# A change to a kernel

A Trainium2 kernel in raw Bass. Each change is traced through the code before it is run; then its result is given, and at the end why.

## The inputs

From the reference program:

~~~python
kernel_name = 'mk_gnn_preln_d1_gnn_r8_42dbf4'
_drawn_inputs = setup_inputs
def setup_inputs(seed: int=0):
    np.random.seed(seed)
    _w = jnp.asarray
    def _rec_inputs():
        import jax
        import jax.numpy as jnp
        _gk = jax.random.key(seed)
        x = -0.0003713 + 1 * jax.random.normal(jax.random.fold_in(_gk, 1), (12500, 128), jnp.float32)
        src = jax.random.randint(jax.random.fold_in(_gk, 2), (200000,), 0, 12500, jnp.int32)
        dst = jax.random.randint(jax.random.fold_in(_gk, 3), (200000,), 0, 12500, jnp.int32)
        _o = jnp.argsort(dst, stable=True)
        src = src[_o]
        dst = dst[_o]
        edge_weight = jax.random.uniform(jax.random.fold_in(_gk, 12), (200000,), jnp.float32, 0.0, 0.999999)
        return (x, src, dst, edge_weight)
    x, src, dst, edge_weight = _rec_inputs()
    def _L0_gnn_setup():
        import jax
        import jax.numpy as jnp
        import numpy as np
        N = 12500
        D = 128
        M = 200000
        TOPK = 16
        DECAY_LAMBDA = 1.0
        key = jax.random.key(seed)
        ks = jax.random.split(key, 7)
        scale = 1.0 / np.sqrt(D)
        return {'node_feats': jax.random.normal(ks[0], (N, D), jnp.float32), 'edge_index': jax.random.randint(ks[1], (2, M), 0, N, dtype=jnp.int64), 'edge_dt': jax.random.uniform(ks[2], (M,), jnp.float32), 'W_self': jax.random.normal(ks[3], (D, D), jnp.float32) * scale, 'W_msg': jax.random.normal(ks[4], (D, D), jnp.float32) * scale, 'W_Q': jax.random.normal(ks[5], (D, D), jnp.float32) * scale, 'W_K': jax.random.normal(ks[6], (D, D), jnp.float32) * scale}
    _L0_gnn_all = _L0_gnn_setup()
    _L0_gnn_in = {k: v for k, v in _L0_gnn_all.items() if k in ('W_self', 'W_msg', 'W_Q', 'W_K')}
    del _L0_gnn_all
    return {'x': x, 'src': src, 'dst': dst, 'edge_weight': edge_weight, 'L0_gnn_W_self': _L0_gnn_in['W_self'], 'L0_gnn_W_msg': _L0_gnn_in['W_msg'], 'L0_gnn_W_Q': _L0_gnn_in['W_Q'], 'L0_gnn_W_K': _L0_gnn_in['W_K']}
def setup_inputs(seed=0):
    import zlib
    import numpy as np
    out = dict(_drawn_inputs(seed))
    spreads = {}
    factors = {}
    for name, (base, spread) in spreads.items():
        noise = np.random.default_rng([zlib.crc32(name.encode()), seed]).standard_normal(out[name].shape)
        drawn = base * np.exp(spread * noise) if base else spread * noise
        out[name] = jnp.asarray(drawn.astype(out[name].dtype))
    for name, factor in factors.items():
        out[name] = (out[name] * factor).astype(out[name].dtype)
    return out
~~~

## The kernel

This version passes the check below. Parts that the changes do not touch are left out, as marked.

~~~python
import concourse.bass as bass
from concourse import mybir
from contextlib import ExitStack
class Line:
    def __init__(self, sem, names):
        self.sem, self.names = sem, names
        self.done = 0
    def mark(self, ins, b, name):
        at = b * len(self.names) + self.names.index(name)
        assert at == self.done, (b, name, self.done)
        self.done += 1
        ins.then_inc(self.sem, 1)
    def at(self, b, name):
        return b * len(self.names) + self.names.index(name) + 1
    def wait(self, eng, b, name):
        if b >= 0:
            eng.wait_ge(self.sem, self.at(b, name))
def gnn_kernel(nc, x, src, dst, ew, w_self, w_msg, w_q, w_k, out):
    f32, i32, bf16, i16 = mybir.dt.float32, mybir.dt.int32, mybir.dt.bfloat16, mybir.dt.int16
    ALU, ACT, AX = mybir.AluOpType, mybir.ActivationFunctionType, mybir.AxisListType
    N, D, M = 12500, 128, 200000
    NB, B = 125, 100
    T, TP, SLOT = 18, 18, 48
    DW = 3 * SLOT + 2
    CAP = T * 128
    RUN = 1600
    NR = M // RUN
    MP = M + CAP
    ROWS = 98
    SCALE = 1.0 / D ** 0.5
    NEG = -3.0e38
    TAKEN = -3.4e38
    LEAST = -2.0e38
    TINY = 1.0e-30
    EPS = 1e-5
    GG = [4, 4, 4, 2, 4]
    GQ = [4, 4, 4, 4, 2]
    OC = [0, 6, 12, 18]
    RED = [8, 10]
    GP = [5, 5, 4, 4]
    SURE = 16
    AHEAD = 4
    CH = [16, 16, 16, 14, 14, 12, 10]
    NCH = len(CH)
    C0 = [sum(CH[:c]) for c in range(NCH + 1)]
    RBC = 3
    CP = [4, 4, 4, 4, 4, 4, 3]
    H = nc.dram_tensor("H_table", [N, D], f32, kind="Internal").ap()
    D16 = nc.dram_tensor("D16_table", [1, MP], i16, kind="Internal").ap()
    META = nc.dram_tensor("META_table", [4, MP], f32, kind="Internal").ap()
    ctx = ExitStack()
    with ctx:
        def sb(name, shape, dt=f32):
            return ctx.enter_context(nc.sbuf_tensor(name, shape, dt))
        def pb(name):
            return ctx.enter_context(nc.psum_tensor(name, [128, 512], f32))
        def sem(name):
            return ctx.enter_context(nc.semaphore(name))
        iota = sb("iota", [128, 128])
        pidx = sb("pidx", [128, 1])
        ident = sb("ident", [128, 128])
        boff = sb("boff", [128, B])
        boffp = sb("boffp", [128, B])
        identb = sb("identb", [128, 128], bf16)
        thr = sb("thr", [128, 1])
        ones = sb("ones", [128, 1])
        wts = sb("wts", [128, 4, 128])
        A = sb("A", [128, 128])
        WsT = sb("WsT", [128, 128])
        WmT = sb("WmT", [128, 128])
        zc = sb("zc", [128, 1])
        epsc = sb("epsc", [128, 1])
        X = sb("X", [128, ROWS, 128])
        st6 = sb("st6", [128, ROWS, 6])
        mean = sb("mean", [128, ROWS])
        dif = sb("dif", [128, ROWS])
        var = sb("var", [128, ROWS])
        rstd = sb("rstd", [128, ROWS])
        nmr = sb("nmr", [128, ROWS])
        rawt = sb("rawi", [128, RUN + 1], i32)
        rawi = rawt[0:NR, :]
        rawd = sb("rawd", [NR, RUN + 1])
        ewtt = sb("ewt", [128, RUN])
        ewt = ewtt[0:NR, :]
        stt = sb("stt", [NR, RUN])
        carry = sb("carry", [NR, 1])
        cmask = sb("cmask", [NR, NR])
        ctmp = sb("ctmp", [NR, NR])
        pad = sb("pad", [4, CAP])
        pad16 = sb("pad16", [1, CAP], i16)
        dst16 = sb("dst16", [NR, RUN], i16)
        cnt1 = sb("cnt1", [128, 1])
        win = sb("win", [128, 1])
        wini = sb("wini", [128, 1], i32)
        cnt2 = sb("cnt2", [128, 1])
        rb = sb("rb", [128, 1])
        rbrow = sb("rbrow", [1, 128], i32)
        rbf = sb("rbf", [1, 128])
        alrow = sb("alrow", [1, 128], i32)
        alf = sb("alf", [1, 128])
        cprow = sb("cprow", [1, 128], i32)
        MR = [sb(f"MR{q}", [128, 128]) for q in range(2)]
        dec_ = [sb(f"dec{q}", [128, TP]) for q in range(3)]
        idx = [sb(f"idx{q}", [128, TP], i32) for q in range(3)]
        dB = [a[:, 0:T * 64].bitcast(i16) for a in (rawt, ewtt)]
        hb = [sb(f"hb{q}", [128, 128]) for q in range(2)]
        xb = [sb(f"xb{q}", [128, 128]) for q in range(2)]
        hT = [sb(f"hT{q}", [128, 128]) for q in range(5)]
        G3 = [sb(f"G3{q}", [128, 3, 128], bf16) for q in range(2)]
        Gr = sb("Gr", [128, 128])
        Et = [sb(f"E{q}", [128, T * 128]) for q in range(2)] + [
            X[:, a:a + T, :].rearrange("p t d -> p (t d)") for a in (26, 26 + T)]
        P = X[:, 26 + 2 * T:26 + 3 * T, :].rearrange("p t d -> p (t d)")
        junk = X[:, 26 + 3 * T:26 + 4 * T, :].rearrange("p t d -> p (t d)")
        OT = [sb(f"OT{q}", [128, T, 128], bf16) for q in range(3)]
        O = [sb(f"O{q}", [128, T * 128], bf16) for q in range(3)]
        D01 = [sb(f"D01{q}", [128, T, SLOT], bf16) for q in range(3)]
        Dm = sb("Dm", [128, T, DW], bf16)
        DmW = Dm[:, :, :].rearrange("p t c -> p (t c)").bitcast(f32).rearrange("p (t c) -> p t c", t=T)
        srct = sb("srct", [NR, RUN])
        dect = sb("dect", [NR, RUN])
        eid, neq, dec = Et[0][0:NR, 0:RUN], Et[1][0:NR, 0:RUN], dect[:, :]
        srcf = srct[:, :]
        srci = srcf.bitcast(i32)
        wrunt = sb("wrun", [128, RUN], i32)
        wjunkt = sb("wjunk", [128, RUN], bf16)
        wrun, wjunk = wrunt[:, :], wjunkt[:, :]
        s = sb("s", [128, TP])
        sd = [sb(f"sd{q}", [128, TP]) for q in range(2)]
        s2 = sb("s2", [128, TP, 2], bf16)
        s2w = s2[:, :, :].rearrange("p t k -> p (t k)").bitcast(f32)
        sr = sb("sr", [128, TP])
        w = sb("w", [128, TP])
        dx = sb("dx", [128, TP])
        ed = sb("ed", [128, TP])
        ge = sb("ge", [128, TP])
        gr = sb("gr", [128, TP])
        DEG = sb("DEG", [128, B])
        CNT = sb("CNT", [128, B])
        pen = sb("pen", [128, SLOT])
        Sm = sb("Sm", [128, SLOT])
        S2 = sb("S2", [128, SLOT])
        over = sb("over", [128, SLOT])
        v8 = sb("v8", [128, 16])
        neg = sb("neg", [128, 1])
        ex = sb("ex", [128, SLOT])
        wk = sb("wk", [128, SLOT])
        den = sb("den", [128, 1])
        rden = sb("rden", [128, 1])
        V = sb("V", [128, 3])
        Vr = sb("Vr", [128, 3])
        V3 = sb("V3", [128, 3, 3], bf16)
        we = sb("we", [128, TP, 3])
        Us = sb("Us", [128, 128])
        ob = [sb(f"ob{q}", [128, 128]) for q in range(2)]
        def weighted(b):
            return P if b < B - 1 else junk
        hot = X[:, 16, 0:B]
        hrow = X[0:1, 17:21, :].rearrange("p a b -> p (a b)")
        hgap, hnone, hlost = (X[0:1, k, :] for k in (21, 22, 23))
        hint = sb("hint", [1, B + 1], i32)
        bcol = sb("bcol", [128, 1])
        FM = sb("FM", [128, 4])
        fidx = sb("fidx", [128, 1], i32)
        fdl = sb("fdl", [128, 1])
        fs = sb("fs", [128, 2])
        tie = sb("tie", [128, 4])
        FE, FOT, FO, GF, DG, FW, FP, UA, EQ, KP, CU = (X[:, k, :] for k in range(11))
        C1, C2 = X[:, 12:14, :].rearrange("p a b -> p (a b)"), X[:, 14:16, :].rearrange("p a b -> p (a b)")
        FC = 16 + 128
        pAW = pb("pAW")
        pA, pW = pAW[:, 0:128], pAW[:, 128:128 + 9 * T].rearrange("p (t i v) -> p t i v", i=3, v=3)
        pBC = pb("pBC")
        pB, pC = pBC[:, 0:128], pBC[:, 128:256]
        pG = [pb(f"pG{g}") for g in range(3)]
        pS = pb("pS")
        pHM, pL = pS[:, 160:160 + TP], pS[:, 192:192 + TP]
        pU = pb("pU")
        pO = pU[:, 128:256]
        pT = pb("pT")
        def gx(g):
            return pG[g][:, :] if g < 3 else pS[:, 256:512] if g == 3 else pT[:, :]
        s_x = [sem(f"s_x{c}") for c in range(NCH)]
        s_w = sem("s_w")
        s_dst = sem("s_dst")
        s_src = sem("s_src")
        s_ew = sem("s_ew")
        s_io = sem("s_io")
        s_v = sem("s_v")
        s_a = sem("s_a")
        s_p = sem("s_p")
        s_run = sem("s_run")
        s_ht = sem("s_ht")
        s_mt = sem("s_mt")
        s_mr = [sem(f"s_mr{q}") for q in range(2)]
        s_db = [sem(f"s_db{q}") for q in range(2)]
        s_hb = [sem(f"s_hb{q}") for q in range(2)]
        s_xb = [sem(f"s_xb{q}") for q in range(2)]
        s_st = [sem(f"s_st{q}") for q in range(2)]
        s_g = sem("s_g")
        s_er = sem("s_er")
        s_gp = [sem(f"s_gp{k}") for k in range(AHEAD)]
        s_relay = sem("s_relay")
        s_fl = sem("s_fl")
        s_fg = sem("s_fg")
        s_tick = sem("s_tick")
        SEL = ["deg", "pen", "Shm", "Sl", "Sm", "m8a", "top", "mr1", "m8b", "thr", "cnt", "rec", "Vh", "Vr", "Vm", "Vl"]
        VM = Line(sem("VM"), [f"s{g}" for g in range(5)] + ["r0", "r1", "sd", "sh", "sr", "sm", "sl", "sw", "D"])
        VW = Line(sem("VW"), SEL + ["we", "dx", "ge", "gr", "w"])
        VF = Line(sem("VF"), ["fin"])
        VA = Line(sem("VA"), ["idx", "dec", "D01"])
        VB = Line(sem("VB"), ["Gr", "Gl"])
        VO = Line(sem("VO"), ["O0", "O1", "O2"])
        PG = Line(sem("PG"), ["Gx0", "Gx1", "Gx2", "Gx3"])
        PX = Line(sem("PX"), ["Gx4"])
        PT = Line(sem("PT"), [f"T{g}" for g in range(5)])
        PM = Line(sem("PM"), ["agg0", "agg1", "agg2", "agg3", "out"])
        PS_ = Line(sem("PSc"), ["Sc"])
        PW = Line(sem("PW"), ["Wx"])
        PA = Line(sem("PA"), ["mT"])
        PB = Line(sem("PB"), ["hT", "G"])
        LP = Line(sem("LP"), ["P2", "P3"])
        AC = Line(sem("AC"), ["cp"])
        AX_ = Line(sem("AX"), ["den"])
        AE = Line(sem("AE"), ["ed"])
        AT = Line(sem("AT"), [f"T{g}" for g in range(5)])
        AU = Line(sem("AU"), ["U"])
        AM = Line(sem("AM"), ["P0", "P1", "P2", "P3"])
        AB = Line(sem("AB"), ["hT", "Gh", "Gm"])
        g0 = [sum(GG[:g]) for g in range(5)]
        q0 = [sum(GQ[:g]) for g in range(5)]
        p0 = [sum(GP[:g]) for g in range(4)]
        def landed(eng, b, t):
            if b >= 0:
                k = t % AHEAD
                eng.wait_ge(s_gp[k], 16 * ((3 if k < 2 else 4) * b + t // AHEAD + (0 if k == 1 else 1)))
        class Once:
            def __init__(self, sm, names):
                self.sem, self.names, self.done = sm, names, 0
            def mark(self, ins, name):
                assert self.names[self.done] == name, (name, self.names[self.done])
                self.done += 1
                ins.then_inc(self.sem, 1)
            def wait(self, eng, name):
                eng.wait_ge(self.sem, self.names.index(name) + 1)
        vn = ["zero", "ident", "identb", "mr0", "rawd", "neq", "val", "scan", "c1", "winr", "win", "wini",
              "ctmp", "carry", "stt"]
        for c in range(NCH + 1):
            if c < NCH:
                vn += [f"{k}{c}" for k in ("bn", "sum", "dif", "mean", "sq", "m2", "var")]
            if c > 0:
                vn += [f"rstd{c - 1}", f"nmr{c - 1}"]
            if c == RBC:
                vn += ["cnt2", "rb"]
            if c == RBC + 1:
                vn += ["rbrow", "rbf", "al", "alf", "step", "cp"]
        vn += ["zero2"]
        VS = Once(s_v, vn)
        AS = Once(s_a, ["dec", "d16", "srcf", "A", "WsT", "WmT"] + ["sq0"] + [f"{k}{c - 1 + (k == 'sq')}" for c in range(1, NCH) for k in ("sq", "h")] + [f"h{NCH - 1}"])
        PS = Once(s_p, ["smp", "A", "WsT", "WmT", "last", "rb"])
        IO = Once(s_io, ["iota", "pidx", "boff", "boffp", "thr", "eid", "cmask", "pad", "pad16", "slot"] +
                  [f"{k}{c}" for c in range(NCH) for k in ("n", "h")])
        xr = x[0:127 * ROWS, :].rearrange("(p r) d -> p r d", r=ROWS)
        hr = H[0:127 * ROWS, :].rearrange("(p r) d -> p r d", r=ROWS)
        tail = N - ROWS
        first = 127 * ROWS - tail
        nht = sum(2 + (max(C0[c], first) < C0[c + 1]) for c in range(NCH))
        dst2 = dst.rearrange("(p r) -> p r", r=RUN)
        src2 = src.rearrange("(p r) -> p r", r=RUN)
        ew2 = ew.rearrange("(p r) -> p r", r=RUN)
        PARTS = [(0, 112), (112, 127)]
        R_ = slice(0, NB)
        def step(engine, fn, dmas=0):
            return ("step", engine, fn, dmas)
        def repeat(kind, steps):
            return (kind, None, steps, 0)
        def fetch(e, v):
            for k in (0, 1, 3):
                last = e.dma_start(FM[:, k:k + 1], META[k, bass.ds(v["e0"], 128)].rearrange("(p a) -> p a", a=1),
                                   allow_slow_non_contiguous=True).then_inc(s_fl, 16)
            return last
        SCORES = [
            step("SP", fetch, 3),
            step("DVE", lambda e, v: (e.tensor_copy(fidx[:, :], FM[:, 0:1]),
                                      e.tensor_tensor(fdl[:, :], FM[:, 1:2], bcol[:, :], ALU.subtract))[-1]),
            step("Pool", lambda e, v: e.indirect_dma_start(
                out=FE, out_offset=None, in_=H,
                in_offset=bass.IndirectOffsetOnAxis(ap=fidx[:, 0:1], axis=0)).then_inc(s_fg, 16), 1),
            step("DVE", lambda e, v: e.tensor_scalar(FOT, iota[:, :], fdl[:, 0:1], None, ALU.is_equal)),
            step("PE", lambda e, v: e.transpose(pA[R_, 0:128], FOT[:, R_], ident[:, :])),
            step("ACT", lambda e, v: e.activation(FO[R_, :], pA[R_, 0:128], ACT.Copy)),
            step("PE", lambda e, v: e.matmul(pB[:, 0:128], lhsT=FO[R_, :], rhs=GF[R_, :], start=True, stop=True)),
            step("DVE", lambda e, v: e.tensor_tensor_reduce(out=DG, in0=FE, in1=pB[:, 0:128], scale=1.0, scalar=0.0,
                                                            op0=ALU.mult, op1=ALU.add, accum_out=fs[:, 0:1])),
            step("DVE", lambda e, v: e.tensor_tensor(fs[:, 1:2], fs[:, 0:1], FM[:, 3:4], ALU.mult)),
            step("DVE", lambda e, v: e.tensor_scalar(DG, ident[:, :], fs[:, 1:2], None, ALU.mult)),
            step("PE", lambda e, v: e.matmul(pS[R_, 0:128], lhsT=FOT[:, R_], rhs=DG, start=True, stop=True)),
            step("DVE", lambda e, v: e.tensor_scalar(EQ[R_, :], FO[R_, :], 1.0, -NEG, ALU.subtract, ALU.mult)),
            step("DVE", lambda e, v: e.tensor_tensor(C1[R_, 16:FC], pS[R_, 0:128], EQ[R_, :], ALU.add)),
        ]
        BEST = [
            step("DVE", lambda e, v: e.max(v8[R_, 0:8], C1[R_, 0:FC])),
            step("DVE", lambda e, v: e.match_replace(C2[R_, 0:FC], v8[R_, 0:8], C1[R_, 0:FC], TAKEN)),
            step("DVE", lambda e, v: e.max(v8[R_, 8:16], C2[R_, 0:FC])),
            step("DVE", lambda e, v: e.tensor_copy(C1[R_, 0:16], v8[R_, 0:16])),
        ]
        MIX = [
            step("DVE", lambda e, v: (e.scalar_tensor_tensor(EQ[R_, :], C1[R_, 16:FC], v8[R_, 15:16], FO[R_, :], ALU.is_equal, ALU.mult),
                                      e.tensor_scalar(KP[R_, :], C1[R_, 16:FC], v8[R_, 15:16], None, ALU.is_gt))[-1]),
            step("DVE", lambda e, v: e.tensor_tensor_scan(CU[R_, :], EQ[R_, :], EQ[R_, :], tie[R_, 0:1], ALU.add, ALU.max)),
            step("DVE", lambda e, v: e.tensor_copy(tie[R_, 0:1], CU[R_, 127:128])),
            step("DVE", lambda e, v: e.scalar_tensor_tensor(EQ[R_, :], CU[R_, :], tie[R_, 1:2], EQ[R_, :], ALU.is_le, ALU.mult)),
            step("DVE", lambda e, v: e.tensor_tensor(KP[R_, :], KP[R_, :], EQ[R_, :], ALU.add)),
            step("ACT", lambda e, v: e.activation(FW[R_, :], C1[R_, 16:FC], ACT.Exp, bias=neg[R_, :])),
            step("DVE", lambda e, v: e.scalar_tensor_tensor(FW[R_, :], FW[R_, :], rden[R_, 0:1], KP[R_, :], ALU.mult, ALU.mult)),
            step("PE", lambda e, v: e.transpose(pB[:, R_], FW[R_, :], ident[R_, R_])),
            step("ACT", lambda e, v: e.activation(FP[:, R_], pB[:, R_], ACT.Copy)),
            step("PE", lambda e, v: e.matmul(pU[:, R_], lhsT=FE, rhs=FP[:, R_], start=True, stop=True)),
            step("DVE", lambda e, v: e.tensor_tensor(UA[:, R_], UA[:, R_], pU[:, R_], ALU.add)),
        ]
        HEAVY = [
            step("SP", lambda e, v: (e.dma_start(hb[0][R_, :], H[bass.ds(v["b"] * NB, NB), :]).then_inc(s_fl, 16),
                                     e.dma_start(xb[0][R_, :], x[bass.ds(v["b"] * NB, NB), :]).then_inc(s_fl, 16)), 2),
            step("DVE", lambda e, v: (e.memset(UA, 0.0), e.memset(C1[:, 0:16], NEG), e.memset(tie[:, 0:1], 0.0),
                                      e.tensor_copy(bcol[:, :], boff[:, bass.ds(v["b"], 1)]))[-1]),
            step("PE", lambda e, v: e.transpose(pB[:, R_], hb[0][R_, :], ident[R_, R_])),
            step("ACT", lambda e, v: e.activation(hT[0][:, R_], pB[:, R_], ACT.Copy)),
            step("PE", lambda e, v: e.matmul(pA[R_, 0:128], lhsT=hT[0][:, R_], rhs=A[:, :], start=True, stop=True)),
            step("ACT", lambda e, v: e.activation(GF[R_, :], pA[R_, 0:128], ACT.Copy)),
            repeat("edges", SCORES + BEST),
            step("DVE", lambda e, v: e.tensor_scalar(neg[R_, :], v8[R_, 0:1], -1.0, None, ALU.mult)),
            step("ACT", lambda e, v: e.activation(ex[R_, 0:16], v8[R_, 0:16], ACT.Exp, bias=neg[R_, :])),
            step("DVE", lambda e, v: e.tensor_scalar(wk[R_, 0:16], v8[R_, 0:16], v8[R_, 15:16], None, ALU.is_equal)),
            step("DVE", lambda e, v: e.tensor_reduce(tie[R_, 1:2], wk[R_, 0:16], AX.X, ALU.add)),
            step("DVE", lambda e, v: e.tensor_reduce(den[R_, :], ex[R_, 0:16], AX.X, ALU.add)),
            step("DVE", lambda e, v: e.reciprocal(rden[R_, :], den[R_, :])),
            repeat("edges", SCORES + MIX),
            step("PE", lambda e, v: (e.matmul(pO[R_, :], lhsT=hT[0][:, R_], rhs=WsT[:, :], start=True, stop=False),
                                     e.matmul(pO[R_, :], lhsT=UA[:, R_], rhs=WmT[:, :], start=False, stop=True))[-1]),
            step("DVE", lambda e, v: e.scalar_tensor_tensor(ob[0][R_, :], pO[R_, :], 0.0, xb[0][R_, :], ALU.max, ALU.add)),
            step("SP", lambda e, v: e.dma_start(out[bass.ds(v["b"] * NB, NB), :], ob[0][R_, :]).then_inc(s_fl, 16), 1),
        ]
        FLAGS = [
            step("DVE", lambda e, v: e.tensor_scalar(hot[R_, :], CNT[R_, :], float(SURE), None, ALU.is_gt)),
            step("DVE", lambda e, v: e.scalar_tensor_tensor(hot[R_, :], DEG[R_, :], float(SLOT), hot[R_, :], ALU.is_gt, ALU.max)),
            step("PE", lambda e, v: e.matmul(pS[0:1, 0:B], lhsT=ones[R_, :], rhs=hot[R_, :], start=True, stop=True)),
            step("DVE", lambda e, v: (e.tensor_scalar(hrow[:, 0:B], pS[0:1, 0:B], 0.0, None, ALU.is_gt),
                                      e.tensor_tensor(hrow[:, B:2 * B], rbf[0:1, 1:B + 1], alf[0:1, 0:B], ALU.subtract),
                                      e.tensor_tensor(hrow[:, 2 * B:3 * B], alf[0:1, 1:B + 1], alf[0:1, 0:B], ALU.subtract))[-1]),
            step("DVE", lambda e, v: (e.tensor_scalar(hgap[:, 1:B + 1], hrow[:, 2 * B:3 * B], float((T - 1) * 128), None, ALU.is_gt),
                                      e.tensor_scalar(hnone[:, 1:B + 1], hrow[:, 2 * B:3 * B], 0.0, None, ALU.is_equal),
# ... lines 352 to 360 left out
        CLOSE = [step("SP", None)]
        def relay(eng, me):
# ... lines 363 to 366 left out
            def held(sm, value):
                eng.wait_ge(sm, value)
                eng.sem_inc(s_tick, 1)
            def walk(steps):
                behind = 0
                for kind, engine, what, dmas in steps:
# ... lines 373 to 379 left out
                    if engine == me:
# ... lines 381 to 389 left out
                        if dmas > 0:
                            eng.reg_add(mine, mine, 16 * dmas)
                            held(s_fl if me == "SP" else s_fg, mine)
                            eng.sem_inc(s_relay, 1)
                        else:
                            ins.then_inc(s_relay, 1)
                    behind += 1
                if behind:
                    eng.reg_add(place, place, behind)
            def general():
                walk(CLOSE)
                held(s_relay, place)
                some = eng.value_load(hint[0:1, B:B + 1], min_val=0, max_val=B)
                with eng.If(some > 0):
                    with eng.Fori(0, B) as b:
                        v["b"] = b
                        this = eng.value_load(hint[0:1, bass.ds(b, 1)], min_val=0, max_val=1)
                        with eng.If(this > 0):
                            v["r0"] = eng.value_load(rbrow[0:1, bass.ds(b, 1)], min_val=0, max_val=M)
                            v["r1"] = eng.value_load(rbrow[0:1, bass.ds(b + 1, 1)], min_val=0, max_val=M)
                            walk(HEAVY)
# ... lines 411 to 426 left out
            def put(row, tile):
                eng.dma_start(META[row, 0:M].rearrange("(p r) -> p r", r=RUN), tile).then_inc(s_mt, 16)
# ... lines 429 to 439 left out
            IO.wait(eng, "slot")
            put(2, stt[:, :])
            def meta(b):
                q = b % 2
                PA.wait(eng, b - 2, "mT")
                r = eng.value_load(alrow[0:1, b:b + 1], min_val=0, max_val=M)
                for k in range(4):
                    eng.dma_start(MR[q][32 * k:32 * k + T, :],
                                  META[k, bass.ds(r, CAP)].rearrange("(t e) -> t e", e=128)).then_inc(s_mr[q], 16)
            def spread(b):
                q = b % 2
                VO.wait(eng, b - 2, "O2")
                r = eng.value_load(alrow[0:1, b:b + 1], min_val=0, max_val=M)
                eng.dma_start(dB[q][:, :], D16[0:1, bass.ds(r, CAP)].to_broadcast([128, CAP])).then_inc(s_db[q], 16)
            def load_h(b):
                q = b % 2
                PB.wait(eng, b - 2, "hT")
                eng.dma_start(hb[q][0:NB, :], H[b * NB:(b + 1) * NB, :]).then_inc(s_hb[q], 16)
            def load_x(b):
                q = b % 2
                VF.wait(eng, b - 2, "fin")
                eng.dma_start(xb[q][0:NB, :], x[b * NB:(b + 1) * NB, :]).then_inc(s_xb[q], 16)
            def store(b):
                VF.wait(eng, b, "fin")
                eng.dma_start(out[b * NB:(b + 1) * NB, :], ob[b % 2][0:NB, :]).then_inc(s_st[b % 2], 16)
            for c in range(NCH):
                a, z = C0[c], C0[c + 1]
                AS.wait(eng, f"h{c}")
                IO.wait(eng, f"h{c}")
                for p, q in PARTS:
                    eng.dma_start(hr[p:q, a:z, :], X[p:q, a:z, :]).then_inc(s_ht, 16)
                lo = max(a, first)
                if lo < z:
                    eng.dma_start(H[tail + lo:tail + z, :].rearrange("(p r) d -> p r d", p=1), X[127:128, lo:z, :]).then_inc(s_ht, 16)
                if c == NCH - 4:
                    VS.wait(eng, "mr0")
                    VS.wait(eng, "cp")
                    eng.wait_ge(s_mt, 16 * 7)
                    meta(0)
                if c == NCH - 3:
                    meta(1)
            AS.wait(eng, "dec")
            spread(0)
            spread(1)
            meta(2)
            meta(3)
            eng.wait_ge(s_ht, 16 * nht)
            load_h(0)
            load_h(1)
            load_h(2)
            spread(2)
            for j in range(B):
                if j + 4 < B:
                    meta(j + 4)
                if j + 3 < B:
                    load_h(j + 3)
                if j + 3 < B:
                    spread(j + 3)
                load_x(j)
                if j >= 2:
                    store(j - 2)
            store(B - 2)
            store(B - 1)
            eng.wait_ge(s_st[0], 16 * (B // 2))
            eng.wait_ge(s_st[1], 16 * (B // 2))
            walk, general = relay(eng, "SP")
            walk(FLAGS)
            general()
        @block.gpsimd
        def _(eng):
            small = dict(allow_small_or_imprecise_dtypes=True)
            IO.mark(eng.iota(iota[:, :], pattern=[[1, 128]], base=0, channel_multiplier=0, **small), "iota")
            IO.mark(eng.iota(pidx[:, :], pattern=[[0, 1]], base=0, channel_multiplier=1, **small), "pidx")
            IO.mark(eng.iota(boff[:, :], pattern=[[NB, B]], base=0, channel_multiplier=0, **small), "boff")
            IO.mark(eng.iota(boffp[:, :], pattern=[[NB, B]], base=0, channel_multiplier=1, **small), "boffp")
            IO.mark(eng.iota(thr[:, :], pattern=[[0, 1]], base=0, channel_multiplier=NB, **small), "thr")
            IO.mark(eng.iota(eid, pattern=[[1, RUN]], base=0, channel_multiplier=RUN, **small), "eid")
            IO.mark(eng.iota(cmask[:, :], pattern=[[-1, NR]], base=0, channel_multiplier=1, **small), "cmask")
            VS.wait(eng, "wini")
            eng.indirect_dma_start(out=wrun, out_offset=None, in_=dst2,
                                   in_offset=bass.IndirectOffsetOnAxis(ap=wini[:, 0:1], axis=0)).then_inc(s_run, 16)
            IO.mark(eng.iota(pad[:, :], pattern=[[0, CAP]], base=0, channel_multiplier=-1, **small), "pad")
            IO.mark(eng.iota(pad16[:, :], pattern=[[0, CAP]], base=-1, channel_multiplier=0, **small), "pad16")
            VS.wait(eng, "stt")
            IO.mark(eng.tensor_tensor(stt[:, :], eid, stt[:, :], ALU.subtract), "slot")
            for c in range(NCH):
                VS.wait(eng, f"nmr{c}")
                for r in range(C0[c], C0[c] + CP[c]):
                    last = eng.tensor_scalar(X[:, r, :], X[:, r, :], rstd[:, r:r + 1], nmr[:, r:r + 1], ALU.mult, ALU.add)
                IO.mark(last, f"n{c}")
                IO.wait(eng, f"n{c}")
                rows = X[:, C0[c]:C0[c] + CP[c], :]
                IO.mark(eng.tensor_scalar(rows, rows, 0.0, None, ALU.max), f"h{c}")
            VS.wait(eng, "cp")
            VS.wait(eng, "zero")
            eng.wait_ge(s_ht, 16 * nht)
            def gather(b, t, signal):
                q = b % 4
                return eng.indirect_dma_start(
                    out=Et[q][:, t * 128:(t + 1) * 128], out_offset=None, in_=H,
                    in_offset=bass.IndirectOffsetOnAxis(ap=idx[b % 3][:, t:t + 1], axis=0)).then_inc(signal, 16)
            total = eng.alloc_register("total")
            eng.reg_mov(total, 0)
            def edges_of(b):
                r0 = eng.value_load(alrow[0:1, b:b + 1], min_val=0, max_val=M)
                r1 = eng.value_load(alrow[0:1, b + 1:b + 2], min_val=0, max_val=M)
                return eng.snap(r1 - r0, min_val=0, max_val=M)
            n = edges_of(0)
            for b in range(B):
                VA.wait(eng, b, "idx")
                PM.wait(eng, b - 4, "agg3")
                if b == 2:
                    VS.wait(eng, "zero2")
                AC.wait(eng, b - 4, "cp")
                for t in range(SURE, T):
                    landed(eng, b - 1, t - AHEAD)
                    with eng.If(n > (t - 1) * 128):
                        gather(b, t, s_g)
                        eng.reg_add(total, total, 16)
                eng.reg_add(total, total, 16)
                for t in range(1 if b else 0, SURE):
                    if t < AHEAD:
                        landed(eng, b - 1, SURE - AHEAD + t)
                    elif t == AHEAD and b > 0:
                        landed(eng, b - 1, SURE - AHEAD)
                    elif t == AHEAD + 1:
                        eng.wait_ge(s_g, total)
                        eng.sem_inc(s_er, 1)
                    else:
                        landed(eng, b, t - AHEAD)
                    gather(b, t, s_g if t == 1 else s_gp[t % AHEAD])
                if b + 1 < B:
                    n = edges_of(b + 1)
            walk, general = relay(eng, "Pool")
            walk(FLAGS)
            general()
        @block.vector
        def _(eng):
            for q in range(2):
                eng.memset(Et[q][:, 16 * 128:], 0.0)
            eng.memset(zc[:, :], 0.0)
            eng.memset(epsc[:, :], EPS)
            eng.memset(ones[:, :], 1.0)
            eng.memset(s[:, :], 0.0)
            eng.memset(Dm[:, :, 3 * SLOT:], 1.0)
            VS.mark(eng.memset(rawi[0:1, 0:1], -1), "zero")
            IO.wait(eng, "pidx")
            VS.mark(eng.tensor_scalar(ident[:, :], iota[:, :], pidx[:, 0:1], None, ALU.is_equal), "ident")
            VS.mark(eng.tensor_scalar(identb[:, :], iota[:, :], pidx[:, 0:1], None, ALU.is_equal), "identb")
            eng.memset(MR[0][:, :], 0.0)
            VS.mark(eng.memset(MR[1][:, :], 0.0), "mr0")
            eng.wait_ge(s_dst, 32)
            VS.wait(eng, "zero")
            VS.mark(eng.tensor_copy(rawd[:, :], rawi[:, :]), "rawd")
            VS.wait(eng, "rawd")
            VS.mark(eng.tensor_tensor(neq, rawd[:, 1:], rawd[:, 0:RUN], ALU.not_equal), "neq")
            VS.wait(eng, "neq")
            IO.wait(eng, "cmask")
            VS.mark(eng.tensor_tensor(neq, neq, eid, ALU.mult), "val")
            VS.wait(eng, "val")
            VS.mark(eng.tensor_tensor_scan(stt[:, :], neq, neq, 0.0, ALU.max, ALU.max), "scan")
            PS.wait(eng, "smp")
            VS.mark(eng.tensor_scalar(wjunk[:, 0:NR], pG[0][:, 0:NR], thr[:, 0:1], 0.0, ALU.is_lt, ALU.add,
                                      accum_out=cnt1[:, :]), "c1")
            VS.wait(eng, "c1")
            VS.mark(eng.tensor_scalar(win[:, :], cnt1[:, :], -1.0, 0.0, ALU.add, ALU.max), "winr")
            VS.wait(eng, "winr")
            VS.mark(eng.tensor_scalar(rb[:, :], win[:, :], float(RUN), None, ALU.mult), "win")
            VS.mark(eng.tensor_copy(wini[:, :], win[:, :]), "wini")
            PS.wait(eng, "last")
            VS.mark(eng.scalar_tensor_tensor(ctmp[:, :], cmask[:, :], 0.0, pG[1][0:NR, 0:NR], ALU.is_gt, ALU.mult), "ctmp")
            VS.wait(eng, "ctmp")
            VS.mark(eng.tensor_reduce(carry[:, :], ctmp[:, :], AX.X, ALU.max), "carry")
            VS.wait(eng, "carry")
            VS.mark(eng.tensor_scalar(stt[:, :], stt[:, :], carry[:, 0:1], None, ALU.max), "stt")
            def stats(c):
                a, z = C0[c], C0[c + 1]
                eng.wait_ge(s_x[c], 48)
                for r in range(a, z):
                    last = eng.bn_stats(st6[:, r, :], X[:, r, :])
                VS.mark(last, f"bn{c}")
                VS.wait(eng, f"bn{c}")
                me, mo = st6[:, a:z, 1], st6[:, a:z, 4]
                VS.mark(eng.tensor_tensor(mean[:, a:z], me, mo, ALU.add), f"sum{c}")
                VS.mark(eng.tensor_tensor(dif[:, a:z], me, mo, ALU.subtract), f"dif{c}")
                VS.wait(eng, f"dif{c}")
                VS.mark(eng.tensor_scalar(mean[:, a:z], mean[:, a:z], 0.5, None, ALU.mult), f"mean{c}")
                VS.mark(eng.tensor_tensor(dif[:, a:z], dif[:, a:z], dif[:, a:z], ALU.mult), f"sq{c}")
                VS.mark(eng.tensor_tensor(var[:, a:z], st6[:, a:z, 2], st6[:, a:z, 5], ALU.add), f"m2{c}")
                VS.wait(eng, f"m2{c}")
                VS.mark(eng.scalar_tensor_tensor(var[:, a:z], dif[:, a:z], D / 4.0, var[:, a:z], ALU.mult, ALU.add), f"var{c}")
            def norms(c):
                a, z = C0[c], C0[c + 1]
                AS.wait(eng, f"sq{c}")
                VS.mark(eng.reciprocal(rstd[:, a:z], rstd[:, a:z]), f"rstd{c}")
                VS.wait(eng, f"rstd{c}")
                VS.mark(eng.scalar_tensor_tensor(nmr[:, a:z], mean[:, a:z], -1.0, rstd[:, a:z], ALU.mult, ALU.mult), f"nmr{c}")
            for c in range(NCH + 1):
                if c < NCH:
                    stats(c)
                if c > 0:
                    norms(c - 1)
                if c == RBC:
                    eng.wait_ge(s_run, 16)
                    VS.wait(eng, "wini")
                    VS.mark(eng.tensor_scalar(wjunk, wrun, thr[:, 0:1], 0.0, ALU.is_lt, ALU.add,
                                              accum_out=cnt2[:, :]), "cnt2")
                    VS.wait(eng, "cnt2")
                    VS.mark(eng.tensor_tensor(rb[:, :], rb[:, :], cnt2[:, :], ALU.add), "rb")
                if c == RBC + 1:
                    PS.wait(eng, "rb")
                    VS.mark(eng.tensor_copy(rbrow[:, :], pU[0:1, 0:128]), "rbrow")
                    VS.mark(eng.tensor_copy(rbf[:, :], pU[0:1, 0:128]), "rbf")
                    VS.wait(eng, "rbrow")
                    VS.mark(eng.tensor_scalar(alrow[:, :], rbrow[:, :], -128, None, ALU.bitwise_and), "al")
                    VS.wait(eng, "al")
                    VS.mark(eng.tensor_copy(alf[:, :], alrow[:, :]), "alf")
                    VS.mark(eng.tensor_tensor(cprow[:, 1:B + 1], alrow[:, 1:B + 1], alrow[:, 0:B], ALU.subtract), "step")
                    VS.wait(eng, "step")
                    VS.mark(eng.tensor_scalar(cprow[:, 1:B + 1], cprow[:, 1:B + 1], (T - 1) * 128, None, ALU.min), "cp")
            R = slice(0, NB)
            def own(line, b, name, ins):
                line.mark(ins, b, name)
                line.wait(eng, b, name)
            def prep_meta(b):
                q = b % 3
                PA.wait(eng, b, "mT")
                yield VA.mark(eng.tensor_copy(idx[q][:, :], pA[:, 0:TP]), b, "idx")
                yield VA.mark(eng.tensor_copy(dec_[q][:, :], pA[:, 96:96 + TP]), b, "dec")
                yield VA.mark(eng.tensor_tensor(D01[q][:, :, :], iota[:, 0:SLOT].unsqueeze(1).to_broadcast([128, T, SLOT]),
                                                pA[:, 64:64 + TP].unsqueeze(2).to_broadcast([128, T, SLOT]),
                                                ALU.is_equal), b, "D01")
            def rest_of_g(b):
                AB.wait(eng, b, "Gh")
                VB.wait(eng, b - 1, "Gl")
                yield VB.mark(eng.tensor_tensor(Gr[R, :], pB[R, :], G3[b % 2][R, 0, :], ALU.subtract), b, "Gr")
                AB.wait(eng, b, "Gm")
                yield VB.mark(eng.tensor_tensor(G3[b % 2][R, 2, :], Gr[R, :], G3[b % 2][R, 1, :], ALU.subtract), b, "Gl")
            def nodes_of(b):
                q = b % 2
                eng.wait_ge(s_db[q], 16 * (b // 2 + 1))
                PW.wait(eng, b - 3, "Wx")
                for k in range(3):
                    yield VO.mark(eng.tensor_scalar(O[b % 3][:, OC[k] * 128:OC[k + 1] * 128], dB[q][:, OC[k] * 128:OC[k + 1] * 128],
                                                    boffp[:, b:b + 1], None, ALU.is_equal), b, f"O{k}")
            def finish(b):
                q = b % 2
                PM.wait(eng, b, "out")
                eng.wait_ge(s_xb[q], 16 * (b // 2 + 1))
                if b >= 2:
                    eng.wait_ge(s_st[q], 16 * (b // 2))
                yield VF.mark(eng.scalar_tensor_tensor(ob[q][R, :], pO[R, :], 0.0, xb[q][R, :], ALU.max, ALU.add), b, "fin")
            def scores(b):
                for g in range(5):
                    if g == 0:
                        eng.wait_ge(s_er, b + 1)
                    for t in range(max(g0[g], 0 if b == 0 else 2), min(g0[g] + GG[g], SURE)):
                        if t != 1:
                            landed(eng, b, t)
                    if g < 4:
                        PG.wait(eng, b, f"Gx{g}")
                    else:
                        PX.wait(eng, b, "Gx4")
                    c0, n = g0[g] * 128, GG[g] * 128
# ... lines 704 to 707 left out
                for k in range(2):
                    n = RED[k]
                    VM.wait(eng, b, "s1" if k == 0 else "s4")
                    yield VM.mark(eng.tensor_reduce(s[:, t:t + n], junk[:, t * 128:(t + n) * 128].rearrange("p (t d) -> p t d", d=128),
                                                    AX.X, ALU.add), b, f"r{k}")
# ... lines 713 to 726 left out
            def spread_scores(b):
                PS_.wait(eng, b - 1, "Sc")
                VM.wait(eng, b, "sw")
                eng.tensor_tensor(DmW[:, :, 0:SLOT], D01[b % 3][:, :, :],
                                  pHM.unsqueeze(2).to_broadcast([128, T, SLOT]), ALU.mult)
                yield
                yield VM.mark(eng.tensor_tensor(Dm[:, :, 2 * SLOT:3 * SLOT], D01[b % 3][:, :, :],
                                                pL.unsqueeze(2).to_broadcast([128, T, SLOT]), ALU.mult), b, "D")
            def choose(b):
                def sel(name, ins):
                    VW.mark(ins, b, name)
                def after(name):
                    VW.wait(eng, b, name)
# ... lines 740 to 771 left out
            def weights(b):
                eng.wait_ge(PW.sem, PW.at(b, "Wx"))
                yield VW.mark(eng.tensor_reduce(we[:, :, :], pW.rearrange("p t i v -> p t v i"), AX.X, ALU.add), b, "we")
                VW.wait(eng, b, "we")
                yield VW.mark(eng.tensor_tensor(dx[:, :], sd[b % 2][:, :], we[:, :, 0], ALU.add), b, "dx")
                yield VW.mark(eng.tensor_tensor(ge[:, :], sd[b % 2][:, :], we[:, :, 1], ALU.is_ge), b, "ge")
                VW.wait(eng, b, "ge")
                yield VW.mark(eng.tensor_tensor(gr[:, :], ge[:, :], we[:, :, 2], ALU.mult), b, "gr")
                eng.wait_ge(AE.sem, AE.at(b, "ed"))
                AM.wait(eng, b - 1, "P3")
                VW.wait(eng, b, "gr")
                yield VW.mark(eng.tensor_tensor(w[:, :], gr[:, :], ed[:, :], ALU.mult), b, "w")
            def run(*parts):
                parts = list(parts)
                while parts:
                    parts = [p for p in parts if next(p, "end") != "end"]
            def then(*parts):
                for p in parts:
                    yield from p
            def some(b, part):
                return part(b) if 0 <= b < B else iter(())
            run(prep_meta(0))
            run(prep_meta(1))
# ... lines 795 to 800 left out
            for b in range(B + 2):
# ... lines 802 to 804 left out
                now = then(some(b, scores), some(b, split_scores))
                for _ in range(3 if b < B else 0):
                    next(now)
                run(now, picks, some(b + 2, prep_meta))
# ... lines 809 to 812 left out
                if b == B:
# ... lines 814 to 822 left out
                    walk(FLAGS[2:])
                else:
                    run(some(b - 2, finish))
                run(later_g)
# ... lines 827 to 829 left out
        def _(eng):
# ... lines 831 to 852 left out
            def turn(b):
                PM.wait(eng, b - 5, "out")
                eng.wait_ge(PB.sem, PB.at(b, "hT"))
                AB.mark(eng.activation(hT[b % 5][:, 0:NB], pC[:, 0:NB], ACT.Copy), b, "hT")
            def split(b):
                q = b % 2
                eng.wait_ge(PB.sem, PB.at(b, "G"))
                PG.wait(eng, b - 2, "Gx3")
                PX.wait(eng, b - 2, "Gx4")
                AB.mark(eng.activation(G3[q][0:NB, 0, :], pB[0:NB, :], ACT.Copy), b, "Gh")
            def split_rest(b):
                VB.wait(eng, b, "Gr")
                AB.mark(eng.activation(G3[b % 2][0:NB, 1, :], Gr[0:NB, :], ACT.Copy), b, "Gm")
            def turned_nodes(b, g):
                eng.wait_ge(PT.sem, PT.at(b, f"T{g}"))
                AT.mark(eng.activation(OT[b % 3][:, q0[g]:q0[g] + GQ[g], :].rearrange("p t n -> p (t n)"),
                                       pT[:, 0:GQ[g] * 128], ACT.Copy), b, f"T{g}")
            def share(b):
                for t in range(SURE - AHEAD, SURE):
                    landed(eng, b - 1, t)
                eng.wait_ge(s_er, b)
                PM.wait(eng, b - 4, "agg3")
                at = eng.value_load(cprow[0:1, b:b + 1], min_val=0, max_val=(T - 1) * 128)
                AC.mark(eng.activation(Et[b % 4][:, 0:128], Et[(b - 1) % 4][:, bass.ds(at, 128)], ACT.Copy), b - 1, "cp")
            VS.wait(eng, "cp")
            def mixed(b):
                PM.wait(eng, b, "agg3")
                AU.mark(eng.activation(Us[:, 0:NB], pU[:, 0:NB], ACT.Copy), b, "U")
            def best(b):
                eng.wait_ge(VW.sem, VW.at(b, "m8b"))
                AX_.mark(eng.activation(ex[0:NB, 0:16], v8[0:NB, :], ACT.Exp, bias=V[0:NB, 0:1], accum_out=den[0:NB, :]), b, "den")
            def above(b):
                eng.wait_ge(VW.sem, VW.at(b, "dx"))
                AE.mark(eng.activation(ed[:, :], dx[:, :], ACT.Exp), b, "ed")
            def shares_of(c, g):
                for t in range(p0[g], p0[g] + GP[g]):
                    last = eng.activation(weighted(c)[:, t * 128:t * 128 + NB], OT[c % 3][:, t, 0:NB], ACT.Copy, scale=w[:, t:t + 1])
                AM.mark(last, c, f"P{g}")
# ... lines 891 to 896 left out
            for b in range(B + 2):
# ... lines 898 to 922 left out
                for g in range(4):
                    if 0 <= c < B and (c < B - 1 or g < 2):
                        shares_of(c, g)
            walk, general = relay(eng, "ACT")
# ... lines 927 to 929 left out
        def _(eng):
# ... lines 931 to 943 left out
            def prep_a(b):
                q = b % 2
                eng.wait_ge(s_mr[q], 64 * (b // 2 + 1))
                VA.wait(eng, b - 1, "D01")
                PA.mark(eng.transpose(pA, MR[q][:, :], ident[:, :]), b, "mT")
            def turn(b):
                q = b % 2
                eng.wait_ge(s_hb[q], 16 * (b // 2 + 1))
                VB.wait(eng, b - 1, "Gr")
                PB.mark(eng.transpose(pC[:, 0:NB], hb[q][0:NB, :], ident[0:NB, 0:NB]), b, "hT")
            def project(b):
                AB.wait(eng, b, "hT")
                PB.mark(eng.matmul(pB[0:NB, :], lhsT=hT[b % 5][:, 0:NB], rhs=A[:, :], start=True, stop=True), b, "G")
            def expand(b, g):
                for k in range(GG[g]):
                    t = g0[g] + k
                    for i in range(3):
                        last = eng.matmul(gx(g)[:, k * 128:(k + 1) * 128], lhsT=O[b % 3][0:NB, t * 128:(t + 1) * 128],
                                          rhs=G3[b % 2][0:NB, i, :], start=(i == 0), stop=(i == 2))
                return last
            def turn_nodes(b, g):
                if g == 0:
                    VM.wait(eng, b - 1, "s4")
                else:
                    AT.wait(eng, b, f"T{g - 1}")
                for k in range(GQ[g]):
                    t = q0[g] + k
                    last = eng.matmul(pT[:, k * 128:(k + 1) * 128], lhsT=O[b % 3][0:NB, t * 128:(t + 1) * 128],
                                      rhs=identb[0:NB, :], start=True, stop=True)
                PT.mark(last, b, f"T{g}")
            def output(d):
                AU.wait(eng, d, "U")
                eng.matmul(pO[0:NB, :], lhsT=hT[d % 5][:, 0:NB], rhs=WsT[:, :], start=True, stop=False)
                PM.mark(eng.matmul(pO[0:NB, :], lhsT=Us[:, 0:NB], rhs=WmT[:, :], start=False, stop=True), d, "out")
            def gather_weights(b):
                VW.wait(eng, b, "Vl")
                VW.wait(eng, b - 1, "we")
                for t in range(T):
                    last = eng.matmul(pW[:, t, :, :].rearrange("p i v -> p (i v)"), lhsT=O[b % 3][0:NB, t * 128:(t + 1) * 128],
                                      rhs=V3[0:NB, :, :].rearrange("p i v -> p (i v)"), start=True, stop=True)
                PW.mark(last, b, "Wx")
            def aggregate(d):
                VF.wait(eng, d - 1, "fin")
                for g in range(4):
                    if d < B - 1 or g < 2:
                        AM.wait(eng, d, f"P{g}")
                    else:
                        LP.wait(eng, 0, f"P{g}")
                    for t in range(p0[g], p0[g] + GP[g]):
                        last = eng.matmul(pU[:, 0:NB], lhsT=Et[d % 4][:, t * 128:(t + 1) * 128], rhs=weighted(d)[:, t * 128:t * 128 + NB],
                                          start=(t == 0), stop=(t == T - 1))
                    PM.mark(last, d, f"agg{g}")
            def scatter_scores(b):
                VM.wait(eng, b, "D")
                for t in range(T):
                    last = eng.matmul(pS[:, 0:3 * SLOT + 1], lhsT=OT[b % 3][:, t, :], rhs=Dm[:, t, 0:3 * SLOT + 1], start=(t == 0), stop=(t == T - 1))
                PS_.mark(last, b, "Sc")
# ... lines 1001 to 1057 left out
_INS = ["x", "src", "dst", "edge_weight", "L0_gnn_W_self", "L0_gnn_W_msg", "L0_gnn_W_Q", "L0_gnn_W_K"]
def kernel(**inputs):
# ... lines 1060 to 1065 left out
    for name in _INS:
        a = _np.ascontiguousarray(inputs[name])
        arrays[f"in_{name}"] = a
        args.append(nc.dram_tensor(f"in_{name}", a.shape, _mybir.dt.from_np(a.dtype), kind="ExternalInput").ap())
    args.append(nc.dram_tensor("out_0", (12500, 128), _mybir.dt.float32, kind="ExternalOutput").ap())
# ... lines 1071 to 1074 left out
~~~

## The check

Each version is built for the chip and then run in the instruction-level simulator with its race detector on. The run must end, and the outputs must be finite and agree with the reference within bounds. A version can fail by a data race, a semaphore race, a deadlock, NaN or inf, wrong values, a read of memory that it has not written, or a refusal by the build. The simulator fills memory that was never written with NaN and refuses most reads of bytes that still belong to an earlier tile.

## Change 1, to the kernel above

~~~diff
--- before.py
+++ after.py
@@ -39,7 +39,7 @@
     RED = [8, 10]
     GP = [5, 5, 4, 4]
     SURE = 16
-    AHEAD = 4
+    AHEAD = 8
     CH = [16, 16, 16, 14, 14, 12, 10]
     NCH = len(CH)
     C0 = [sum(CH[:c]) for c in range(NCH + 1)]
@@ -233,7 +233,7 @@
         def landed(eng, b, t):
             if b >= 0:
                 k = t % AHEAD
-                eng.wait_ge(s_gp[k], 16 * ((3 if k < 2 else 4) * b + t // AHEAD + (0 if k == 1 else 1)))
+                eng.wait_ge(s_gp[k], 16 * ((1 if k < 2 else 2) * b + t // AHEAD + (0 if k == 1 else 1)))
         class Once:
             def __init__(self, sm, names):
                 self.sem, self.names, self.done = sm, names, 0
@@ -552,21 +552,20 @@
                     VS.wait(eng, "zero2")
                 AC.wait(eng, b - 4, "cp")
                 for t in range(SURE, T):
-                    landed(eng, b - 1, t - AHEAD)
                     with eng.If(n > (t - 1) * 128):
                         gather(b, t, s_g)
                         eng.reg_add(total, total, 16)
                 eng.reg_add(total, total, 16)
                 for t in range(1 if b else 0, SURE):
-                    if t < AHEAD:
-                        landed(eng, b - 1, SURE - AHEAD + t)
-                    elif t == AHEAD and b > 0:
-                        landed(eng, b - 1, SURE - AHEAD)
-                    elif t == AHEAD + 1:
+                    if t in (AHEAD, AHEAD + 1) and b > 0:
+                        landed(eng, b - 1, t)
+                    elif t >= AHEAD and t != AHEAD + 1:
+                        landed(eng, b, t - AHEAD)
+                    elif t < AHEAD and t != 1:
+                        landed(eng, b - 1, t + AHEAD)
+                    if t == 5:
                         eng.wait_ge(s_g, total)
                         eng.sem_inc(s_er, 1)
-                    else:
-                        landed(eng, b, t - AHEAD)
                     gather(b, t, s_g if t == 1 else s_gp[t % AHEAD])
                 if b + 1 < B:
                     n = edges_of(b + 1)
~~~

### Trace

1. Hunks in order.
   - `AHEAD = 8`: resizes `s_gp` from four to eight semaphores, changes `k = t % AHEAD` in `landed`, and changes the `share` loop `range(SURE - AHEAD, SURE)` from 12..15 to 8..15.
   - `landed`: the per-batch factor becomes 1 for k < 2 and 2 otherwise.
   - Pool, tiles 16 and 17: the `landed(eng, b - 1, t - AHEAD)` before the conditional gathers goes away.
   - Pool, tiles 0..15: the wait before each gather is redistributed. The `s_g` wait and the `s_er` increment move under `if t == 5`. Buffers touched are `Et[b % 4]` and `idx[b % 3]`; no shape and no PSUM bank changes.

2. Does the count in `landed` match the increments? Gathers signal `s_g if t == 1 else s_gp[t % AHEAD]`, over `range(1 if b else 0, SURE)`.
   - k = 0: batch 0 gives t = 0 and 8, later batches only t = 8. After (b, 8) there are b + 2 increments. The formula gives b + 1 + 1 = b + 2. For (0, 0) it gives 1, which is right.
   - k = 1: t = 1 goes to `s_g`, so only t = 9 counts. After (b, 9) there are b + 1; the formula gives b + 1 + 0.
   - k = 2..7: two per batch. (b, k) is 2b + 1 and (b, k + 8) is 2b + 2; the formula gives exactly those.
   With b = 50: (50, 8) waits for 832 and 52 increments exist; (50, 13) waits for 16 · 102 and 102 exist. The last is (99, 15), 16 · 200. All agree. `landed` with t = 1 would be wrong, but no printed caller passes it: `scores` has `if t != 1`, Pool skips it, and `share` starts at 8.

3. Can two gathers be in flight on one `s_gp[k]`? The Trainium skill's DMA page states that completion increments from two DMAs sharing a semaphore mix, so a wait can pass early. Walk Pool.
   - Batch 0: t = 0..7 call `landed` with b − 1 = −1 or skip, which does nothing; each k is fresh, with t = 1 on `s_g`. t = 8: the first test fails on `b > 0`, the `elif` calls `landed(0, 0)`, value 16. t = 9: neither branch applies; `s_gp[1]` is still at zero, so nothing is pending. t = 10..15: `landed(0, 2..7)`.
   - Batch b > 0: t = 1 has no wait and uses `s_g`. t = 2..7 call `landed(b - 1, 10..15)`, the previous user of each k. t = 8 calls `landed(b - 1, 8)`, and t = 9 calls `landed(b - 1, 9)`. t = 10..15 call `landed(b, 2..7)`.
   Every gather on a given k is issued only after the previous one's full count, so each threshold has one meeting DMA. No increment is ambiguous.

4. Does `s_g` keep that property? In one batch it carries tiles 16 and 17 (conditional) and tile 1. `total` is raised by 16 inside each taken If and once unconditionally, and tile 1 is issued at t = 1. At t = 5, `eng.wait_ge(s_g, total)` asks for the whole sum, so all have landed. Batch b + 1's `s_g` gathers come later in Pool's stream. `t == 5` is reached once in every batch, 0 included, so `s_er` becomes b + 1 during batch b. The old position, `AHEAD + 1`, was also 5.

5. Removed waits before tiles 16 and 17: did they order anything beyond rate? They waited on (b − 1, 12) and (b − 1, 13). The new gathers write `Et[b % 4]` tiles 16 and 17, a different buffer from batch b − 1's. The earlier owner, b − 4, is closed by `PM.wait(eng, b - 4, "agg3")` and `AC.wait(eng, b - 4, "cp")`, both still ahead of them. `VA.wait(eng, b, "idx")` covers the offsets read. Aliased buffers 2 and 3 keep `VS.wait(eng, "zero2")` at b = 2; batch 3 follows on the same queue. Nothing is exposed there.

6. Is a weaker `s_er` relied on? Previously, by t = 5 Pool had waited for (b − 1, 12..15); now for (b − 1, 10..13). Tiles 14, 15, 8 and 9 of b − 1 have had no wait of their own on Pool when `s_er` reaches b + 1. Consumers:
   - `scores(b)` waits `s_er` at b + 1 for tile 1 and the overflow tiles, which the `s_g` wait settles, and calls `landed(eng, b, t)` itself for each t from 2 to 15 (batch 0 also t = 0) before its group's reads.
   - `share(b)` reads any tile of `Et[(b - 1) % 4]`. It waits `landed(b - 1, 8..15)`. Values 2(b − 1) + 2 on k = 2..7 also include tiles 2..7; `s_er >= b` includes tile 1 and tiles 16 and 17 of b − 1. For b = 1, `s_gp[0] >= 32` includes tile 0. Later tile 0s are written by ACT's own earlier copy, which this diff leaves alone.
   So neither reader needed the stronger Pool state.

7. `idx` reuse: can DVE overwrite offsets that a gather in flight still reads? In loop trip b, `prep_meta(b + 2)` writes `idx[(b + 2) % 3]`, the buffer of batch b − 1. `scores(b - 1)` on the same DVE stream has waited for tiles 2..15 of b − 1 and, through `s_er >= b`, tile 1 and overflow. Batch 0's tile 0 is waited for as well. Concretely, trip 1 writes `idx[0]` for batch 3 after `scores(0)` finished all five groups. All readers are complete, with eight ahead as with four.

8. `Et` readers on PE: `aggregate(d)` reads all 18 tiles after `AM` shares, which depend on weights produced after `scores(d)`. The landing facts pass through DVE. The exact lines inside `choose` and `split_scores` are left out and unchanged.

9. Could Pool wait on itself or round a cycle? Every new wait names a gather issued earlier in Pool's own stream: (b, t − 8) precedes t, and batch b − 1 precedes b. At b = 1, t = 2 waits `s_gp[2] >= 32`, supplied by (0, 2) and (0, 10). DVE's and ACT's waits need Pool to progress, while Pool needs only `VA` idx b, written two trips before, and batch b − 4 results. ACT's `share(b)` asks for batch b − 1 only. No cycle forms.

10. Resources: four more semaphores. The printed declarations sum to about 65, far below the 256 of the skill's overview. In flight there are at most eight paced gathers plus three on `s_g`, each of 128 rows: about 1,400 row descriptors per direction, spread over 16 engines. The skill's hang page blames overflow of a 16 KiB per partition carveout; sixteen partitions of it for one direction would hold 16,384 descriptors of 16 bytes, well clear.

11. Weighing: the count arithmetic, the in-flight rule, the readers and the reuse of `idx` and `Et` all close. The riskiest access is `share(b)` reading a late tile of batch b − 1; `for t in range(SURE - AHEAD, SURE): landed(eng, b - 1, t)` closes it because the range grows with `AHEAD`. What remains is any use of `s_gp` in left-out lines. The forecast is a pass.

Verdict before the run: it passes the check (chance of passing: 91 in 100).

### Result

The version passed the check. It also gave the right result on a Trainium2 chip.

## Why change 1 passed

A near version deadlocked:

~~~text
DeadlockException: Deadlock detected!
simulate(): machine quiescent with 41 timeline(s) still parked — deadlock:
  core 0 I-15592: parked on SemWait { wait: SyncWait { sync_type: semaphore, id: 131, ant_name: Some("s_gp1"), wait_mode: sem_ge_imm, wait_value: Some(32), wait_reg: None }, receive_overhead_ns: 11 }
  core 0 I-26531: parked on SemWait { wait: SyncWait { sync_type: semaphore, id: 150, ant_name: Some("PT"), wait_mode: sem_ge_imm, wait_value: Some(11), wait_reg: None }, receive_overhead_ns: 8 }
[cut]
~~~

From that version to this one:

~~~diff
--- before.py
+++ after.py
@@ -558,7 +558,9 @@
                 eng.reg_add(total, total, 16)
                 for t in range(1 if b else 0, SURE):
-                    if t >= AHEAD and t != AHEAD + 1:
-                        landed(eng, b - 1 if t == AHEAD and b else b, t - AHEAD if t > AHEAD or b == 0 else AHEAD)
-                    elif t != 1:
+                    if t in (AHEAD, AHEAD + 1) and b > 0:
+                        landed(eng, b - 1, t)
+                    elif t >= AHEAD and t != AHEAD + 1:
+                        landed(eng, b, t - AHEAD)
+                    elif t < AHEAD and t != 1:
                         landed(eng, b - 1, t + AHEAD)
                     if t == 5:
~~~

The easiest place to break is `s_gp[1]`, the odd semaphore: tile 1 signals `s_g`, so `s_gp[1]` gains 16 per batch, from tile 9 alone. The wait that Pool makes here on `s_gp[1]` before issuing (b, 9) is therefore the one for (b - 1, 9). `if t in (AHEAD, AHEAD + 1) and b > 0:` followed by `landed(eng, b - 1, t)` gives k = 1 and 16 · ((b - 1) + 1 + 0) = 16b, which is 16 at batch 1, already supplied by (0, 9).

In the near version t = 9 failed the first test and fell into `elif t != 1:`, calling `landed(eng, b - 1, t + AHEAD)` with tile index 17. That gives k = 1 and 16 · ((b - 1) + 2) = 16(b + 1). At batch 1 this is 32, while only (0, 9) had signalled; the second 16 would come from (1, 9), which sits behind the wait in Pool's own stream. The message's `s_gp1` wait at 32 has exactly that value. The printed lines do not name its engine, and `landed(eng, b, t)` in `scores(1)` asks for 32 at t = 9 too, but that wait also starves once Pool stops before (1, 9). Batch 0 was safe because `if b >= 0` skips. The `PT` wait at 11, which is batch 2's `T0`, is likely downstream of the stalled gathers. The deciding rule is code arithmetic: a wait must not need an increment issued behind it on its own queue.

The trace in hindsight. The forecast was right. Steps 2 and 3 decided it: the count for k = 1 and the `t = 9 calls landed(b - 1, 9)` walk are exactly where the near version hung.

Step 8, "reads all 18 tiles after `AM` shares": for the last batch, groups 2 and 3 wait on `LP.wait(eng, 0, f"P{g}")` instead.

Step 9, "Pool needs only `VA` idx b" and batch b - 4 results: it also waits for `VS.wait(eng, "zero2")` at b = 2, as step 5 itself noted. In the same step, "ACT's `share(b)` asks for batch b − 1 only" leaves out its `PM.wait(eng, b - 4, "agg3")`, which asks for an older batch and so closes no cycle.

None of these changes the result. Step 8 leans on left-out lines in `choose` and `split_scores`. The pass settles step 11's doubt about `s_gp` uses in left-out lines for this run, and the chip gave the right result too.

To carry over. When a change deepens a ring of DMA semaphores, recount per semaphore which tiles really signal it, especially one whose first tile signals elsewhere, and check that each wait's threshold is met by gathers issued before it on that queue.
